# A change to a kernel

A Trainium2 kernel in Tile. Each change is traced through the code before it is run; then its result is given, and at the end why.

## The inputs

From the reference program:

~~~python
kernel_name = 'mk_adaln_d1_jaxref_r4_b07c2d'
_drawn_inputs = setup_inputs
def setup_inputs(seed: int=0):
    np.random.seed(seed)
    _w = jnp.asarray
    def _L0_attn_setup():
        import jax, jax.numpy as jnp
        import numpy as np
        B, P, D = (8, 256, 256)
        H, N = (16, 64)
        key = jax.random.key(seed)
        k1, k2, k3 = jax.random.split(key, 3)
        inputs = jax.random.normal(k1, (B, P, D), dtype=jnp.float32)
        w_qkv = jax.random.normal(k2, (H, 3, D, N), dtype=jnp.float32) * 0.05
        w_o = jax.random.normal(k3, (N * H, D), dtype=jnp.float32) * 0.05
        return {'inputs': inputs, 'w_qkv': w_qkv, 'w_o': w_o}
    _L0_attn_in = _L0_attn_setup()
    def _L0_ffn_setup():
        import jax, jax.numpy as jnp
        import numpy as np
        B, S, HID, DFF, E, K = (4, 512, 256, 1024, 8, 512)
        key = jax.random.key(seed)
        ks = jax.random.split(key, 4)
        sc_h = 1.0 / np.sqrt(HID)
        sc_f = 1.0 / np.sqrt(DFF)
        return {'x': jax.random.normal(ks[0], (B, S, HID), jnp.float32), 'router_w': jax.random.normal(ks[1], (HID, E), jnp.float32) * sc_h, 'router_b': jnp.zeros((E,), jnp.float32), 'w1': jax.random.normal(ks[2], (E, HID, DFF), jnp.float32) * sc_h, 'b1': jnp.zeros((E, DFF), jnp.float32), 'w2': jax.random.normal(ks[3], (E, DFF, HID), jnp.float32) * sc_f, 'b2': jnp.zeros((E, HID), jnp.float32)}
    _L0_ffn_in = _L0_ffn_setup()
    _L0_c = _w((lambda *s: np.random.randn(*s).astype(np.float32) * 0.05)(8, 256))
    _L0_wmod = _w((lambda *s: np.random.randn(*s).astype(np.float32) * 0.05)(256, 6 * 256) * 256 ** (-0.5))
    _d = {'L0_attn_inputs': _L0_attn_in['inputs'], 'L0_attn_w_qkv': _L0_attn_in['w_qkv'], 'L0_attn_w_o': _L0_attn_in['w_o'], 'L0_ffn_router_w': _L0_ffn_in['router_w'], 'L0_ffn_router_b': _L0_ffn_in['router_b'], 'L0_ffn_w1': _L0_ffn_in['w1'], 'L0_ffn_b1': _L0_ffn_in['b1'], 'L0_ffn_w2': _L0_ffn_in['w2'], 'L0_ffn_b2': _L0_ffn_in['b2'], 'L0_c': _L0_c, 'L0_wmod': _L0_wmod}
    _x0 = _d['L0_attn_inputs']
    _d['L0_attn_inputs'] = jax.random.normal(jax.random.fold_in(jax.random.key(seed), 1), (8, 1024, 256), dtype=_x0.dtype)
    del _x0
    return _d
def setup_inputs(seed=0):
    import zlib
    import numpy as np
    out = dict(_drawn_inputs(seed))
    spreads = {'L0_ffn_router_b': (0.0, 2.0), 'L0_ffn_b1': (0.0, 2.0), 'L0_ffn_b2': (0.0, 2.0)}
    factors = {'L0_attn_w_qkv': 3.036, 'L0_attn_w_o': 3.014}
    for name, (base, spread) in spreads.items():
        noise = np.random.default_rng([zlib.crc32(name.encode()), seed]).standard_normal(out[name].shape)
        drawn = base * np.exp(spread * noise) if base else spread * noise
        out[name] = jnp.asarray(drawn.astype(out[name].dtype))
    for name, factor in factors.items():
        out[name] = (out[name] * factor).astype(out[name].dtype)
    return out
~~~

## The kernel

This version passes the check below. Parts that the changes do not touch are left out, as marked.

~~~python
from contextlib import ExitStack
import concourse.bass as bass
import concourse.tile as tile
from concourse import mybir
from concourse._compat import with_exitstack
from concourse.masks import make_identity, make_upper_triangular
F32 = mybir.dt.float32
BF16 = mybir.dt.bfloat16
I32 = mybir.dt.int32
AF = mybir.ActivationFunctionType
ALU = mybir.AluOpType
AX = mybir.AxisListType
PSUM = bass.MemoryType.PSUM
DRAM = bass.MemoryType.DRAM
P = 128
EPS = 1e-5
@with_exitstack
def adaln_block(
    ctx: ExitStack,
    tc: tile.TileContext,
    x: bass.AP,
    w_qkv: bass.AP,
    w_o: bass.AP,
    router_w: bass.AP,
    router_b: bass.AP,
    w1: bass.AP,
    b1: bass.AP,
    w2: bass.AP,
    b2: bass.AP,
    c: bass.AP,
    wmod: bass.AP,
    out: bass.AP,
):
    nc = tc.nc
    B, S, D = x.shape
    H, _, _, N = w_qkv.shape
    E, _, F = w1.shape
    K = 512
    KC = D // P
# ... lines 40 to 46 stand in the diff
    scale = 1.0 / N**0.5
    const = ctx.enter_context(tc.tile_pool(name="const", bufs=1))
    dram = ctx.enter_context(tc.tile_pool(name="dram", bufs=1, space=DRAM))
    ident = const.tile([P, P], F32, name="ident")
    make_identity(nc, ident)
    ones = const.tile([P, P], F32, name="ones")
    nc.gpsimd.memset(ones, 1.0)
    mhalf = const.tile([P, 1], F32, name="mhalf")
# ... lines 55 to 62 stand in the diff
    modT = const.tile([P, 2 * KC, B], F32, name="modT")
    mod_d = dram.tile([B, 3 * D], F32, name="mod_d")
    gb_d = dram.tile([B, D], F32, name="gb_d")
    rows_d = dram.tile([B * S, ROW], F32, name="rows_d")
    with tc.tile_pool(name="setup", bufs=1) as sp, tc.tile_pool(
        name="setup_ps", bufs=2, space=PSUM
    ) as spp:
        wm = sp.tile([P, KC, 6 * D], F32, name="wm")
        nc.sync.dma_start(wm, wmod.rearrange("(k p) m -> p k m", p=P))
        c_sb = sp.tile([B, D], F32, name="c_sb")
        nc.scalar.dma_start(c_sb, c)
        sig = sp.tile([B, D], F32, name="sig")
        nc.scalar.activation(sig, c_sb, AF.Exp, scale=-1.0)
        nc.vector.tensor_scalar_add(sig, sig, 1.0)
        nc.vector.reciprocal(sig, sig)
        silu = sp.tile([B, D], F32, name="silu")
        nc.vector.tensor_mul(silu, c_sb, sig)
        sT = sp.tile([P, KC, B], F32, name="sT")
        for k in range(KC):
            pt = spp.tile([P, B], F32, tag="small", name=f"pt{k}")
            nc.tensor.transpose(pt, silu[:, k * P : (k + 1) * P], ident[:B, :B])
            nc.vector.tensor_copy(sT[:, k, :], pt)
        for m in range(2 * KC):
            pm = spp.tile([P, B], F32, tag="small", name=f"pm{m}")
            for k in range(KC):
                nc.tensor.matmul(
                    pm, wm[:, k, m * P : (m + 1) * P], sT[:, k, :],
                    start=(k == 0), stop=(k == KC - 1),
                )
            nc.vector.tensor_scalar_add(modT[:, m, :], pm, 1.0 if m >= KC else 0.0)
        mrow = sp.tile([B, 4 * D], F32, name="mrow")
        for h in range(2):
            pr = spp.tile([B, 2 * D], F32, tag="row", name=f"pr{h}")
            for k in range(KC):
                nc.tensor.matmul(
                    pr, sT[:, k, :], wm[:, k, (2 + 2 * h) * D : (4 + 2 * h) * D],
                    start=(k == 0), stop=(k == KC - 1),
                )
            nc.vector.tensor_copy(mrow[:, 2 * h * D : (2 * h + 2) * D], pr)
        nc.vector.tensor_scalar_add(mrow[:, 2 * D : 3 * D], mrow[:, 2 * D : 3 * D], 1.0)
        for i in (0, 3):
            g = mrow[:, i * D : (i + 1) * D]
            sign = sp.tile([B, D], F32, name=f"sign{i}")
            nc.vector.tensor_scalar(sign, g, 0.0, 2.0, op0=ALU.is_ge, op1=ALU.mult)
            size = sp.tile([B, D], F32, name=f"size{i}")
            nc.vector.scalar_tensor_tensor(size, g, -1.0, g, op0=ALU.mult, op1=ALU.max)
            nc.vector.tensor_scalar_max(size, size, 0.25)
# ... lines 110 to 336 stand in the diff
        w1_sb = wts.tile([P, KC, F], F32, tag="w1", name=f"w1_{e}")
        nc.sync.dma_start(w1_sb, w1[e].rearrange("(k p) f -> p k f", p=P))
        w2_sb = wts.tile([P, FC, D], F32, tag="w2", name=f"w2_{e}")
        nc.scalar.dma_start(w2_sb, w2[e].rearrange("(f p) d -> p f d", p=P))
        b2_sb = wts.tile([1, D], F32, tag="b2", name=f"b2_{e}")
        nc.sync.dma_start(b2_sb, b2[e : e + 1, :])
        ex_w[e] = w1_sb, w2_sb, b2_sb
    load_expert(0)
    load_expert(1)
    rt = ctx.enter_context(tc.tile_pool(name="route", bufs=1))
    lo = rt.tile([P, E, NTT], F32, name="lo")
    ids = rt.tile([P, E, NTT, 2 * KT], BF16, name="ids")
    iota_lo = rt.tile([P, P], F32, name="iota_lo")
    with tc.tile_pool(name="search", bufs=2) as se, tc.tile_pool(
        name="pos", bufs=1
    ) as po_, tc.tile_pool(name="se_ps", bufs=2, space=PSUM) as sps, tc.tile_pool(
        name="pos_ps", bufs=1, space=PSUM
    ) as pps:
        iota_i = po_.tile([P, P], I32, name="iota_i")
        nc.gpsimd.iota(iota_i, pattern=[[1, P]], base=0, channel_multiplier=0)
        nc.vector.tensor_copy(iota_lo, iota_i)
        part_i = po_.tile([P, 1], I32, name="part_i")
        nc.gpsimd.iota(part_i, pattern=[[0, 1]], base=0, channel_multiplier=1)
        part = po_.tile([P, 1], F32, name="part")
        nc.vector.tensor_copy(part, part_i)
        tile_i = po_.tile([P, E, NTT], I32, name="tile_i")
        nc.gpsimd.iota(tile_i, pattern=[[0, E], [1, NTT]], base=0, channel_multiplier=0)
        tile_no = po_.tile([P, E, NTT], F32, name="tile_no")
        nc.vector.tensor_copy(tile_no, tile_i)
        before = po_.tile([P, P], F32, name="before")
        make_upper_triangular(nc, before, 1.0, diag=False)
        thr = po_.tile([P, E], I32, name="thr")
        nc.vector.memset(thr, 0)
        for bit in range(29, -1, -1):
            cand = se.tile([P, E], I32, tag="cand", name=f"cand{bit}")
            nc.vector.tensor_scalar(cand, thr, 1 << bit, None, op0=ALU.bitwise_or)
            above = se.tile([P, E, NTT], F32, tag="above", name=f"above{bit}")
            nc.vector.tensor_tensor(
                above, scores,
                cand.bitcast(F32).unsqueeze(2).to_broadcast([P, E, NTT]), ALU.is_ge,
            )
            cnt = se.tile([P, E], F32, tag="cnt", name=f"cnt{bit}")
            nc.vector.tensor_reduce(cnt, above, AX.X, ALU.add)
            pc = sps.tile([P, E], F32, tag="pc", name=f"pc{bit}")
            nc.tensor.matmul(pc, ones, cnt, start=True, stop=True)
            keep = se.tile([P, E], I32, tag="keep", name=f"keep{bit}")
            nc.vector.tensor_scalar(
                keep, pc, float(K), float(1 << bit), op0=ALU.is_ge, op1=ALU.mult
            )
            nc.vector.tensor_tensor(thr, thr, keep, ALU.bitwise_or)
        thr_b = thr.bitcast(F32).unsqueeze(2).to_broadcast([P, E, NTT])
        mask = po_.tile([P, 2, E, NTT], F32, name="mask")
        gt, eq = mask[:, 0], mask[:, 1]
        nc.vector.tensor_tensor(gt, scores, thr_b, ALU.is_gt)
        nc.vector.tensor_tensor(eq, scores, thr_b, ALU.is_equal)
        p_in = pps.tile([P, 2, E * NTT], F32, name="p_in")
        p_tot = pps.tile([P, 2, E * NTT], F32, name="p_tot")
        for i in range(2):
            m = mask[:, i].rearrange("p e t -> p (e t)")
            nc.tensor.matmul(p_tot[:, i, :], ones, m, start=True, stop=True)
            nc.tensor.matmul(p_in[:, i, :], before, m, start=True, stop=True)
        run = po_.tile([P, 2 * E, NTT], F32, name="run0")
        tot = p_tot.rearrange("p i (e t) -> p (i e) t", t=NTT)
        nc.vector.tensor_copy(run, tot)
        step = 1
        while step < NTT:
            nxt = po_.tile([P, 2 * E, NTT], F32, name=f"run{step}", tag=f"run{step.bit_length() % 2}")
            nc.vector.tensor_copy(nxt[:, :, :step], run[:, :, :step])
            nc.vector.tensor_add(nxt[:, :, step:], run[:, :, step:], run[:, :, : NTT - step])
            run, step = nxt, 2 * step
        pos = po_.tile([P, 2 * E, NTT], F32, name="pos")
        nc.vector.tensor_sub(pos, run, tot)
        nc.vector.tensor_add(
            pos, pos, p_in.rearrange("p i (e t) -> p (i e) t", t=NTT)
        )
        n_gt = run[:, :E, NTT - 1 :].to_broadcast([P, E, NTT])
        nc.vector.tensor_add(pos[:, E:], pos[:, E:], n_gt)
        slot = po_.tile([P, E, NTT], F32, name="slot")
        far = po_.tile([P, E, NTT], F32, name="far")
        nc.vector.tensor_add(far, gt, eq)
        nc.vector.tensor_scalar(far, far, -16384.0, 16384.0, op0=ALU.mult, op1=ALU.add)
        nc.vector.tensor_mul(slot, pos[:, :E], gt)
        nc.vector.tensor_add(slot, slot, far)
        nc.vector.tensor_mul(far, pos[:, E:], eq)
        nc.vector.tensor_add(slot, slot, far)
        hi = po_.tile([P, E, NTT], F32, name="hi")
        nc.vector.tensor_single_scalar(hi, slot, float(P), op=ALU.is_ge)
        for i in range(2, KT):
            nc.vector.scalar_tensor_tensor(
                hi, slot, float(i * P), hi, op0=ALU.is_ge, op1=ALU.add
            )
        nc.vector.scalar_tensor_tensor(lo, hi, -float(P), slot, op0=ALU.mult, op1=ALU.add)
        for i in range(KT):
            nc.vector.scalar_tensor_tensor(
                ids[:, :, :, i], hi, float(i), tile_no, op0=ALU.is_equal, op1=ALU.mult
            )
            nc.vector.tensor_scalar(
                ids[:, :, :, KT + i], hi, float(i), part, op0=ALU.is_equal, op1=ALU.mult
            )
    G = 16
    ew = ctx.enter_context(tc.tile_pool(name="ework", bufs=2))
    ps_ids = ctx.enter_context(tc.tile_pool(name="ps_ids", bufs=1, space=PSUM))
    ps_x = ctx.enter_context(tc.tile_pool(name="ps_x", bufs=2, space=PSUM))
    ps_h = ctx.enter_context(tc.tile_pool(name="ps_h", bufs=3, space=PSUM))
    ps_o = ctx.enter_context(tc.tile_pool(name="ps_o", bufs=2, space=PSUM))
    out_rows = out.rearrange("b s d -> (b s) d")
    chosen = {}
    def choose(e):
        pi = ps_ids.tile([P, 2 * KT], F32, tag="pi", name=f"pi{e}")
        for g in range(NTT // G):
            hot = ew.tile([P, G, P], BF16, tag="hot", name=f"hot{e}_{g}")
            nc.vector.tensor_tensor(
                hot,
                iota_lo.unsqueeze(1).to_broadcast([P, G, P]),
                lo[:, e, g * G : (g + 1) * G].unsqueeze(2).to_broadcast([P, G, P]),
# ... lines 452 to 459 left out
        parts = ew.tile([P, 2 * KT], F32, tag="parts", name=f"parts{e}")
        nc.vector.tensor_copy(parts, pi)
        tok = ew.tile([P, KT], I32, tag="tok", name=f"tok{e}")
        nc.vector.scalar_tensor_tensor(
            tok, parts[:, :KT], float(P), parts[:, KT:], op0=ALU.mult, op1=ALU.add
        )
        bat = ew.tile([P, KT], I32, tag="bat", name=f"bat{e}")
        nc.vector.tensor_single_scalar(
            bat, tok, S.bit_length() - 1, op=ALU.arith_shift_right
        )
        rows, gbs = [], []
        for j in range(KT):
            row = ew.tile([P, ROW], F32, tag=f"row{j}", name=f"erow{e}_{j}")
            nc.gpsimd.indirect_dma_start(
                out=row, out_offset=None, in_=rows_d,
                in_offset=bass.IndirectOffsetOnAxis(ap=tok[:, j : j + 1], axis=0),
            )
            gb = ew.tile([P, D], F32, tag=f"gb{j}", name=f"gb{e}_{j}")
# ... lines 478 to 481 left out
            rows.append(row)
            gbs.append(gb)
        chosen[e] = tok, rows, gbs
    def expert(e):
        tok, rows, gbs = chosen.pop(e)
        w1_sb, w2_sb, b2_sb = ex_w.pop(e)
        xT = ew.tile([P, KC, K], F32, tag="xT", name=f"xT{e}")
        for k in range(KC):
            px = ps_x.tile([P, K], F32, tag="px", name=f"px{e}_{k}")
            for j in range(KT):
                nc.tensor.transpose(
                    px[:, j * P : (j + 1) * P], rows[j][:, k * P : (k + 1) * P], ident
# ... lines 494 to 496 left out
        for f in range(FC):
            ph = ps_h.tile([P, K], F32, tag="ph", name=f"ph{e}_{f}")
            for k in range(KC):
                nc.tensor.matmul(
                    ph, w1_sb[:, k, f * P : (f + 1) * P], xT[:, k, :],
                    start=(k == 0), stop=(k == KC - 1),
                )
            nc.scalar.activation(h1[:, f, :], ph, AF.Relu, bias=b1_sb[:, e, f : f + 1])
        for j in range(KT):
            po = ps_o.tile([P, D], F32, tag="po", name=f"peo{e}_{j}")
            for f in range(FC):
                nc.tensor.matmul(
                    po, h1[:, f, j * P : (j + 1) * P], w2_sb[:, f, :],
                    start=(f == 0), stop=False,
                )
            nc.tensor.matmul(po, ones[:1, :], b2_sb, start=False, stop=True)
            eo = ew.tile([P, D], F32, tag="eo", name=f"eo{e}_{j}", bufs=4)
            nc.vector.scalar_tensor_tensor(
                eo, po, rows[j][:, D + e : D + e + 1], gbs[j], op0=ALU.mult, op1=ALU.mult
            )
            nc.gpsimd.indirect_dma_start(
                out=out_rows,
                out_offset=bass.IndirectOffsetOnAxis(ap=tok[:, j : j + 1], axis=0),
                in_=eo, in_offset=None, compute_op=ALU.add,
            )
    choose(0)
    for e in range(E):
        if e + 1 < E:
            choose(e + 1)
        expert(e)
        if e + 2 < E:
# ... lines 528 to 533 left out
def kernel(**inputs):
# ... lines 535 to 540 left out
    arrays, args = {}, []
    for name in _INS:
        a = _np.ascontiguousarray(inputs[name])
        arrays[f"in_{name}_dram"] = a
        args.append(nc.dram_tensor(f"in_{name}_dram", a.shape, _mybir.dt.from_np(a.dtype), kind="ExternalInput").ap())
    for i, (shape, dtype) in enumerate(_OUTS):
        dt = _mybir.dt.from_np(_np.dtype(dtype))
        args.append(nc.dram_tensor(f"out_{i}_dram", shape, dt, kind="ExternalOutput").ap())
    with _tile.TileContext(nc) as tc:
        adaln_block(tc, *args)
# ... lines 551 to 553 left out
~~~

## The check

Each version is built for the chip and then run in the instruction-level simulator with its race detector on. The run must end, and the outputs must be finite and agree with the reference within bounds. A version can fail by a data race, a semaphore race, a deadlock, NaN or inf, wrong values, a read of memory that it has not written, or a refusal by the build. The simulator fills memory that was never written with NaN and refuses most reads of bytes that still belong to an earlier tile. Tile gives a tile its slot at its first write; tiles of one tag take their slots in the order in which the code first writes them, while other ready work may be reordered; a deadlock over slots is found when the kernel is built. The race detector takes semaphore waits and drains, with what follows from them, as order. Queue order serves between TensorE's matmuls and transposes, except in the row-tile case below; on another engine it does not order a compute instruction's write after an earlier compute instruction's read, whatever the distance. It also counts as data races, when nothing orders them, two engines on one PSUM bank and 32-partition quadrant, reads included; two matmuls from different row tiles of one tiling mode into one bank and quadrant; and two Pool instructions in which different Q7 cores both read or both write the same 16 partitions, the cores being counted from each operand's start partition. A wait on an engine's compute instruction covers its earlier compute instructions. Most reads of SBUF or PSUM bytes last written under another tensor's name are refused, padding included.

## Change 1, to the kernel above

~~~diff
--- before.py
+++ after.py
@@ -40,7 +40,7 @@
     NT = S // P
     NTT = B * NT
     NP = H // 2
-    QB = 256
+    QB = 512
     FC = F // P
     KT = K // P
     ROW = D + E
@@ -55,8 +55,14 @@
     nc.gpsimd.memset(mhalf, -0.5)
     rw = const.tile([P, KC, E], F32, name="rw")
     nc.sync.dma_start(rw, router_w.rearrange("(k p) e -> p k e", p=P))
-    rb = const.tile([1, E], F32, name="rb")
-    nc.sync.dma_start(rb, router_b.rearrange("(o e) -> o e", o=1))
+    rb = const.tile([P, E], F32, name="rb")
+    nc.sync.dma_start(rb, router_b.rearrange("(o e) -> o e", o=1).to_broadcast([P, E]))
+    ident_b = const.tile([P, P], BF16, name="ident_b")
+    nc.vector.tensor_copy(ident_b, ident)
+    three = const.tile([P, P], BF16, name="three")
+    nc.vector.memset(three, 0.0)
+    for j in range(2):
+        nc.vector.memset(three[j * N : j * N + 3, :], 1.0)
     b1_sb = const.tile([P, E, FC], F32, name="b1_sb")
     nc.sync.dma_start(b1_sb, b1.rearrange("e (f p) -> p e f", p=P))
     scores = const.tile([P, E, NTT], F32, name="scores")
@@ -110,227 +116,395 @@
             nc.vector.scalar_tensor_tensor(g, sign, -1.0, size, op0=ALU.add, op1=ALU.mult)
         nc.sync.dma_start(mod_d, mrow[:, : 3 * D])
         nc.sync.dma_start(gb_d, mrow[:, 3 * D :])
-    def rstd_of(pool, mv, name):
-        ve = pool.tile([P, 1], F32, tag="ve", name=f"ve_{name}")
-        nc.gpsimd.tensor_scalar(ve, mv[:, 1:2], EPS, 1.0, op0=ALU.add, op1=ALU.mult)
-        rs = pool.tile([P, 1], F32, tag="rs", name=f"rs_{name}")
-        nc.gpsimd.tensor_tensor(rs, ve, mhalf, ALU.pow)
+    def rstd_of(pool, mv, n, name):
+        ve = pool.tile([P, n], F32, tag="ve", name=f"ve_{name}")
+        nc.gpsimd.tensor_scalar(ve, mv[:, :, 1], EPS, 1.0, op0=ALU.add, op1=ALU.mult)
+        rs = pool.tile([P, n], F32, tag="rs", name=f"rs_{name}")
+        nc.gpsimd.tensor_tensor(rs, ve, mhalf[:, :1].to_broadcast([P, n]), ALU.pow)
         return rs
-    def normed(pool, src, name):
-        st = pool.tile([P, nc.vector.BN_STATS_DIM], F32, tag="st", name=f"st_{name}")
-        nc.vector.bn_stats(st, src)
-        mv = pool.tile([P, nc.vector.BN_AGGR_DIM], F32, tag="mv", name=f"mv_{name}")
-        nc.vector.bn_aggr(mv, st)
-        rs = rstd_of(pool, mv, name)
-        xn = pool.tile([P, D], F32, tag="xn", name=f"xn_{name}")
+    def stats_of(pool, src, n, name):
+        mv = pool.tile([P, n, nc.vector.BN_AGGR_DIM], F32, tag="mv", name=f"mv_{name}")
+        for i in range(n):
+            st = pool.tile([P, nc.vector.BN_STATS_DIM], F32, tag="st", name=f"st_{name}_{i}")
+            nc.vector.bn_stats(st, src[:, i, :])
+            nc.vector.bn_aggr(mv[:, i, :], st)
+        return mv
+    NSU = B * NP * 2
+    LEAD = 5
+    attn = ExitStack()
+    wp = attn.enter_context(tc.tile_pool(name="wts", bufs=1))
+    work = attn.enter_context(tc.tile_pool(name="work", bufs=2))
+    small = attn.enter_context(tc.tile_pool(name="small", bufs=4))
+    ps_s = attn.enter_context(tc.tile_pool(name="ps_s", bufs=3, space=PSUM))
+    ps_av = attn.enter_context(tc.tile_pool(name="ps_av", bufs=1, space=PSUM))
+    ps_m = attn.enter_context(tc.tile_pool(name="ps_m", bufs=1, space=PSUM))
+    wq = wp.tile([P, KC, 3, H, N], F32, name="wq")
+    wo = wp.tile([P, NP, D], F32, name="wo")
+    parts_of = [wp.tile([P, 4, 2, N], BF16, name=f"parts{i}") for i in range(2)]
+    for t in parts_of:
+        nc.vector.memset(t, 0.0)
+    for a in (2, 1, 0):
+        for k in range(KC):
+            nc.scalar.dma_start(
+                wq[:, k, a],
+                w_qkv[:, a, k * P : (k + 1) * P, :].rearrange("h p n -> p h n"),
+            )
+    nc.scalar.dma_start(wo, w_o.rearrange("(i p) d -> p i d", p=P))
+    hTs, mods, qks, vs, oTs = {}, {}, {}, {}, {}
+    maxima, rows_of, probs, sums, avs = {}, {}, {}, {}, {}
+    steps = {}
+    def at(g, where, f, *args):
+        steps.setdefault((g, where), []).append((f, args))
+    def run(g, where):
+        for f, args in steps.pop((g, where), ()):
+            f(*args)
+    ln_x = {}
+    def ln_load(b, t):
+        ln_x[b, t] = small.tile([P, 2, D], F32, tag="lnx", name=f"lnx{b}_{t}", bufs=3)
+        nc.sync.dma_start(
+            ln_x[b, t], x[b, 2 * t * P : (2 * t + 2) * P, :].rearrange("(i p) d -> p i d", p=P)
+        )
+    def ln_stats(b, t):
+        xt = ln_x[b, t]
+        mv = stats_of(small, xt, 2, f"a{b}_{t}")
+        rs = rstd_of(small, mv, 2, f"a{b}_{t}")
+        ln_x[b, t] = xt, mv, rs
+    def ln_norm(b, t):
+        xt, mv, rs = ln_x[b, t]
+        for i in range(2):
+            nc.vector.tensor_scalar(
+                xt[:, i, :], xt[:, i, :], mv[:, i, 0:1], rs[:, i : i + 1],
+                op0=ALU.subtract, op1=ALU.mult,
+            )
+    def ln_out(b, t):
+        if t == 0:
+            hTs[b] = work.tile([P, KC, S], F32, tag="hT", name=f"hT{b}")
+        xt = ln_x.pop((b, t))[0]
+        pt = ps_m.tile([P, KC, 2 * P], F32, tag="mm", name=f"ptx{b}_{t}")
+        for k in range(KC):
+            for i in range(2):
+                for m in range(2):
+                    c0 = k * P + m * N
+                    nc.tensor.matmul(
+                        pt[m * N : (m + 1) * N, k, i * P : (i + 1) * P],
+                        xt[:, i, c0 : c0 + N], ident, start=True, stop=True,
+                    )
+        for k in range(KC):
+            nc.vector.tensor_scalar(
+                hTs[b][:, k, 2 * t * P : (2 * t + 2) * P], pt[:, k, :],
+                modT[:, KC + k, b : b + 1], modT[:, k, b : b + 1],
+                op0=ALU.mult, op1=ALU.add,
+            )
+    def ln_task(b, t, g):
+        at(g - 3, "load", ln_load, b, t)
+        at(g - 1, "pre", ln_stats, b, t)
+        at(g, "pre", ln_norm, b, t)
+        at(g, "m2", ln_out, b, t)
+    def qk_task(b, p, i):
+        a, half = (1, i) if i < 2 else (0, i - 2)
+        if half == 0:
+            qks[b, p, a] = work.tile([P, S], F32, tag="qk"[a], name=f"qk{a}_{b}_{p}")
+        pq = ps_m.tile([P, 512], F32, tag="mm", name=f"pq{b}_{p}_{i}")
+        sl = slice(half * 512, half * 512 + 512)
+        for k in range(KC):
+            for m in range(2):
+                nc.tensor.matmul(
+                    pq[m * N : (m + 1) * N, :], wq[:, k, a, 2 * p + m, :], hTs[b][:, k, sl],
+                    start=(k == 0), stop=(k == KC - 1),
+                )
+        if a == 0:
+            nc.scalar.mul(qks[b, p, a][:, sl], pq, scale)
+        else:
+            nc.scalar.copy(qks[b, p, a][:, sl], pq)
+    def v_task(b, g, t):
+        if t == 0:
+            vs[b, g] = work.tile([P, NT, 4 * N], F32, tag="v", name=f"v{b}_{g}")
+        pv = ps_m.tile([P, 2, 4 * N], F32, tag="mm", name=f"pv{b}_{g}_{t}")
+        for i in range(2):
+            for k in range(KC):
+                for m in range(2):
+                    t0 = (2 * t + i) * P + m * N
+                    nc.tensor.matmul(
+                        pv[m * N : (m + 1) * N, i, :], hTs[b][:, k, t0 : t0 + N],
+                        wq[:, k, 2, 4 * g : 4 * g + 4, :],
+                        start=(k == 0), stop=(k == KC - 1),
+                    )
+        nc.scalar.copy(vs[b, g][:, 2 * t : 2 * t + 2, :], pv)
+    def unit(u):
+        return u // (2 * NP), u // 2 % NP, u % 2
+    def max_mm(u, t, half):
+        b, p, h = unit(u)
+        qt, kt = qks[b, p, 0], qks[b, p, 1]
+        ps = ps_s.tile([P, 2, 512], F32, tag="s", name=f"sm{u}_{t}_{half}")
+        for j in range(2):
+            r = slice(j * N, (j + 1) * N)
+            q0 = h * QB + t * P
+            nc.tensor.matmul(
+                ps[:, j, :], qt[r, q0 : q0 + P], kt[r, half * 512 : half * 512 + 512],
+                start=True, stop=True,
+            )
+        return ps
+    def max_of(u, t, half, ps):
+        if t == 0 and half == 0:
+            maxima[u] = small.tile([P, 4, 2, 2], F32, tag="nmp", name=f"nmp{u}")
+        nc.vector.tensor_reduce(maxima[u][:, t, half, :], ps, AX.X, ALU.max, negate=True)
+    def split_max(u):
+        nmp = maxima.pop(u)
+        nm = small.tile([P, 4, 2], F32, tag="nm", name=f"nm{u}")
+        nc.vector.tensor_tensor(nm, nmp[:, :, 0, :], nmp[:, :, 1, :], ALU.min)
+        part = [parts_of[u % 2][:, :, :, i] for i in range(3)]
+        rest = small.tile([P, 4, 2], F32, tag="rest", name=f"rest{u}")
+        nc.vector.tensor_copy(part[0], nm)
+        nc.vector.tensor_sub(rest, nm, part[0])
+        nc.vector.tensor_copy(part[1], rest)
+        nc.vector.tensor_sub(part[2], rest, part[1])
+    def max_rows(u):
+        pn = ps_m.tile([P, QB], BF16, tag="mm", name=f"pn{u}")
+        for t in range(4):
+            for j in range(2):
+                nc.tensor.transpose(
+                    pn[j * N : (j + 1) * N, t * P : (t + 1) * P],
+                    parts_of[u % 2][:, t, j, :], ident_b,
+                )
+        rows_of[u] = work.tile([P, QB], BF16, tag="nr", name=f"nr{u}")
+        nc.scalar.copy(rows_of[u], pn)
+    def exp_mm(u, c):
+        b, p, h = unit(u)
+        qt, kt = qks[b, p, 0], qks[b, p, 1]
+        ps = ps_s.tile([P, 2, QB], F32, tag="s", name=f"se{u}_{c}")
+        rs = [slice(j * N, (j + 1) * N) for j in range(2)]
+        for j, r in enumerate(rs):
+            nc.tensor.matmul(
+                ps[:, j, :], kt[r, c * P : (c + 1) * P], qt[r, h * QB : (h + 1) * QB],
+                start=True, stop=False,
+            )
+        for j, r in enumerate(rs):
+            nc.tensor.matmul(
+                ps[:, j, :], three[r, :], rows_of[u][r, :], start=False, stop=True
+            )
+        return ps
+    def exp_of(u, c, ps):
+        probs[u, c] = work.tile([P, 2, QB], F32, tag="p", name=f"p{u}_{c}", bufs=8)
+        nc.scalar.activation(probs[u, c], ps, AF.Exp)
+    def values_mm(u, c):
+        b, p, h = unit(u)
+        if c == 0:
+            avs[u] = ps_av.tile([P, QB], F32, tag="av", name=f"av{u}")
+        v, pT = vs[b, p // 2], probs[u, c]
+        for j in range(2):
+            hh = 2 * (p % 2) + j
+            nc.tensor.matmul(
+                avs[u][j * N : (j + 1) * N, :], v[:, c, hh * N : (hh + 1) * N], pT[:, j, :],
+                start=(c == 0), stop=(c == NT - 1),
+            )
+    def values_out(u):
+        b, p, h = unit(u)
+        if h == 0:
+            oTs[b, p] = work.tile([P, S], F32, tag="oT", name=f"oT{b}_{p}", bufs=10)
+        nc.scalar.copy(oTs[b, p][:, h * QB : (h + 1) * QB], avs.pop(u))
+    def add_up(u, i):
+        pts = [probs.pop((u, 2 * i + k)) for k in range(2)]
+        if i % 2 == 0:
+            acc = work.tile([P, 2, QB], F32, tag="acc", name=f"acc{u}_{i}", bufs=3)
+            nc.gpsimd.tensor_tensor(acc, pts[0], pts[1], ALU.add)
+            sums.setdefault(u, []).append(acc)
+        else:
+            acc = sums[u][-1]
+            for pt in pts:
+                nc.gpsimd.tensor_tensor(acc, acc, pt, ALU.add)
+    den_d, rden_d = {}, {}
+    def den_out(u):
+        b, p, h = unit(u)
+        pd = ps_m.tile([P, QB], F32, tag="mm", name=f"pd{u}")
+        for i, acc in enumerate(sums.pop(u)):
+            for j in range(2):
+                nc.tensor.matmul(
+                    pd[j * N : (j + 1) * N, :], ones[:, :N], acc[:, j, :],
+                    start=(i == 0), stop=(i == 1),
+                )
+        den = small.tile([P, QB], F32, tag="den", name=f"den{u}", bufs=2)
+        nc.scalar.copy(den, pd)
+        if h == 0:
+            den_d[b, p] = dram.tile([2, S], F32, name=f"den_d{b}_{p}")
+        nc.sync.dma_start(den_d[b, p][:, h * QB : (h + 1) * QB], den[::N, :])
+    dens = {}
+    def den_load(b, p):
+        dens[b, p] = small.tile([P, 2 * S // P], F32, tag="dq", name=f"dq{b}_{p}", bufs=2)
+        nc.sync.dma_start(
+            dens[b, p], den_d.pop((b, p)).rearrange("j s -> (j s)").rearrange("(p c) -> p c", p=P)
+        )
+    def den_inv(b, p):
+        nc.vector.reciprocal(dens[b, p], dens[b, p])
+        rd = dram.tile([2, S], F32, name=f"rden_d{b}_{p}")
+        nc.sync.dma_start(
+            rd.rearrange("j s -> (j s)").rearrange("(p c) -> p c", p=P), dens.pop((b, p))
+        )
+        rden_d[b, p] = rd
+    def den_spread(b, p):
+        dens[b, p] = work.tile([P, S], F32, tag="rb", name=f"rb{b}_{p}", bufs=1)
+        rd = rden_d.pop((b, p))
+        for j in range(2):
+            nc.sync.dma_start(
+                dens[b, p][j * N : (j + 1) * N, :], rd[j : j + 1, :].to_broadcast([N, S])
+            )
+    def den_mul(b, p):
+        nc.vector.tensor_mul(oTs[b, p], oTs[b, p], dens.pop((b, p)))
+    o_x, o_h = {}, {}
+    def out_load(b, t):
+        if t == 0:
+            mods[b] = work.tile([P, 3, D], F32, tag="mod", name=f"mod{b}", bufs=1)
+            nc.sync.dma_start(
+                mods[b].rearrange("p m d -> p (m d)"),
+                mod_d[b : b + 1, :].to_broadcast([P, 3 * D]),
+            )
+        o_x[b, t] = small.tile([P, 1, D], F32, tag="ox", name=f"ox{b}_{t}", bufs=4)
+        nc.sync.dma_start(o_x[b, t][:, 0, :], x[b, t * P : (t + 1) * P, :])
+    def out_proj(pool, b, t):
+        n = f"{b}_{t}"
+        po = pool.tile([P, D], F32, tag="mm", name=f"po{n}")
+        for p in range(NP):
+            for m in range(2):
+                t0 = t * P + m * N
+                nc.tensor.matmul(
+                    po[m * N : (m + 1) * N, :], oTs[b, p][:, t0 : t0 + N], wo[:, p, :],
+                    start=(p == 0), stop=(p == NP - 1),
+                )
+        x1 = o_x[b, t]
+        tmp = small.tile([P, D], F32, tag="at", name=f"at{n}", bufs=2)
+        nc.vector.tensor_mul(tmp, po, mods[b][:, 0, :])
+        nc.vector.tensor_add(x1[:, 0, :], x1[:, 0, :], tmp)
+        nc.sync.dma_start(out[b, t * P : (t + 1) * P, :], x1[:, 0, :])
+        mv = stats_of(small, x1, 1, f"b{n}")
+        o_h[b, t] = mv, rstd_of(small, mv, 1, f"b{n}")
+    def out_norm(b, t):
+        n = f"{b}_{t}"
+        mv, rs = o_h[b, t]
+        x1 = o_x.pop((b, t))[:, 0, :]
+        row = small.tile([P, ROW], F32, tag="row", name=f"row{n}", bufs=8)
+        h2 = row[:, :D]
         nc.vector.tensor_scalar(
-            xn, src, mv[:, 0:1], rs, op0=ALU.subtract, op1=ALU.mult
+            h2, x1, mv[:, 0, 0:1], rs, op0=ALU.subtract, op1=ALU.mult
         )
-        return xn
-    with tc.tile_pool(name="wts", bufs=1) as wp, tc.tile_pool(
-        name="work", bufs=2
-    ) as work, tc.tile_pool(name="small", bufs=4) as small, tc.tile_pool(
-        name="ps_s", bufs=2, space=PSUM
-    ) as ps_s, tc.tile_pool(name="ps_t", bufs=2, space=PSUM) as ps_t, tc.tile_pool(
-        name="ps_1", bufs=1, space=PSUM
-    ) as ps_1:
-        wq = wp.tile([P, KC, 3, H, N], F32, name="wq")
-        wo = wp.tile([P, NP, D], F32, name="wo")
-        xs, hTs, mods = {}, {}, {}
-        def load_batch(b):
-            xs[b] = work.tile([P, NT, D], F32, tag="x", name=f"x{b}")
-            nc.sync.dma_start(xs[b], x[b].rearrange("(t p) d -> p t d", p=P))
-        load_batch(0)
-        for a in range(3):
+        nc.gpsimd.tensor_mul(h2, h2, mods[b][:, 2, :])
+        nc.gpsimd.tensor_add(h2, h2, mods[b][:, 1, :])
+        o_h[b, t] = row
+    def out_turn(pool, b, t):
+        n = f"{b}_{t}"
+        pt = pool.tile([P, 2, KC, P], F32, tag="mm", name=f"pth{n}")
+        for i in range(2):
+            h2 = o_h[b, t + i]
             for k in range(KC):
-                nc.sync.dma_start(
-                    wq[:, k, a],
-                    w_qkv[:, a, k * P : (k + 1) * P, :].rearrange("h p n -> p h n"),
-                )
-        nc.sync.dma_start(wo, w_o.rearrange("(i p) d -> p i d", p=P))
-        def ln_task(b, t):
-            if t == 0:
-                hTs[b] = work.tile([P, KC, S], F32, tag="hT", name=f"hT{b}")
-            xn = normed(small, xs[b][:, t, :], f"a{b}_{t}")
-            pt = ps_1.tile([P, KC, P], F32, tag="mm", name=f"ptx{b}_{t}")
-            for k in range(KC):
-                nc.tensor.transpose(pt[:, k, :], xn[:, k * P : (k + 1) * P], ident)
-            for k in range(KC):
-                nc.vector.tensor_scalar(
-                    hTs[b][:, k, t * P : (t + 1) * P], pt[:, k, :],
-                    modT[:, KC + k, b : b + 1], modT[:, k, b : b + 1],
-                    op0=ALU.mult, op1=ALU.add,
-                )
-        qks, vs = {}, {}
-        def qk_task(b, p, i):
-            a, half = divmod(i, 2)
-            if half == 0:
-                qks[b, p, a] = work.tile([P, S], F32, tag="qk"[a], name=f"qk{a}_{b}_{p}")
-            pq = ps_1.tile([P, 512], F32, tag="mm", name=f"pq{b}_{p}_{i}")
-            sl = slice(half * 512, half * 512 + 512)
-            for k in range(KC):
-                nc.tensor.matmul(
-                    pq, wq[:, k, a, 2 * p : 2 * p + 2, :], hTs[b][:, k, sl],
-                    start=(k == 0), stop=(k == KC - 1),
-                )
-            if a == 0:
-                nc.scalar.mul(qks[b, p, a][:, sl], pq, scale)
-            else:
-                nc.scalar.copy(qks[b, p, a][:, sl], pq)
-        def v_task(b, g, t):
-            if t == 0:
-                vs[b, g] = work.tile([P, NT, 4 * N], F32, tag="v", name=f"v{b}_{g}")
-            pv = ps_1.tile([P, 4 * N], F32, tag="mm", name=f"pv{b}_{g}_{t}")
-            for k in range(KC):
-                nc.tensor.matmul(
-                    pv, hTs[b][:, k, t * P : (t + 1) * P], wq[:, k, 2, 4 * g : 4 * g + 4, :],
-                    start=(k == 0), stop=(k == KC - 1),
-                )
-            nc.vector.tensor_copy(vs[b, g][:, t, :], pv)
-        units = [(b, p, q) for b in range(B) for p in range(NP) for q in range(NT)]
-        probs, pTs, oTs = {}, {}, {}
-        def scores_of(u):
-            b, p, q = units[u]
-            qt, kt = qks[b, p, 0], qks[b, p, 1]
-            pss = [
-                ps_s.tile([P, S], F32, tag="s", name=f"s{u}_{j}") for j in range(2)
-            ]
-            for half in range(S // 512):
-                for j in range(2):
-                    r = slice(j * N, (j + 1) * N)
-                    sl = slice(half * 512, half * 512 + 512)
+                for m in range(2):
+                    c0 = k * P + m * N
                     nc.tensor.matmul(
-                        pss[j][:, sl], qt[r, q * P : (q + 1) * P], kt[r, sl],
+                        pt[m * N : (m + 1) * N, i, k, :], h2[:, c0 : c0 + N], ident,
                         start=True, stop=True,
                     )
-            for j in range(2):
-                nm = small.tile([P, 1], F32, tag="nm", name=f"nm{u}_{j}")
-                nc.vector.tensor_reduce(nm, pss[j], AX.X, ALU.max, negate=True)
-                pr = work.tile([P, S], F32, tag="p", name=f"p{u}_{j}", bufs=4)
-                den = small.tile([P, 1], F32, tag="den", name=f"den{u}_{j}")
-                nc.scalar.activation(pr, pss[j], AF.Exp, bias=nm, accum_out=den)
-                rden = small.tile([P, 1], F32, tag="rden", name=f"rden{u}_{j}")
-                nc.vector.reciprocal(rden, den)
-                nc.gpsimd.tensor_scalar(pr, pr, rden, 1.0, op0=ALU.mult, op1=ALU.mult)
-                probs[u, j] = pr
-        def transposed(u):
-            b, p, q = units[u]
-            blk, col = divmod(q * P, QB)
-            for j in range(2):
-                if col == 0:
-                    pTs[b, p, blk, j] = work.tile(
-                        [P, NT, QB], F32, tag="pT", name=f"pT{u}_{j}", bufs=4
+        h2T = small.tile([P, 2, KC, P], F32, tag="h2T", name=f"h2T{n}", bufs=1)
+        nc.scalar.copy(h2T, pt)
+        o_x[b, t] = h2T
+    def out_route(pool, b, t):
+        n = f"{b}_{t}"
+        h2T = o_x.pop((b, t))
+        pl = pool.tile([P, 2, E], F32, tag="mm", name=f"pl{n}")
+        for i in range(2):
+            for k in range(KC):
+                for m in range(2):
+                    nc.tensor.matmul(
+                        pl[m * N : (m + 1) * N, i, :], h2T[:, i, k, m * N : (m + 1) * N],
+                        rw[:, k, :], start=(k == 0), stop=(k == KC - 1),
                     )
-                pT, pr = pTs[b, p, blk, j], probs.pop((u, j))
-                for g in range(NT // 4):
-                    pt = ps_t.tile([P, 4, P], F32, tag="t", name=f"t{u}_{j}_{g}")
-                    for i in range(4):
-                        kc = 4 * g + i
-                        nc.tensor.transpose(pt[:, i, :], pr[:, kc * P : (kc + 1) * P], ident)
-                    dst = pT[:, 4 * g : 4 * g + 4, col : col + P]
-                    if g % 2 == 0:
-                        nc.vector.tensor_copy(dst, pt)
-                    else:
-                        nc.scalar.copy(dst, pt)
-        def values_of(u):
-            b, p, q = units[u]
-            blk = q * P // QB
-            if blk == 0:
-                oTs[b, p] = work.tile([P, S], F32, tag="oT", name=f"oT{b}_{p}", bufs=10)
-            pa = ps_1.tile([P, QB], F32, tag="av", name=f"av{u}")
-            pT = [pTs.pop((b, p, blk, j)) for j in range(2)]
-            v = vs[b, p // 2]
-            for kc in range(NT):
-                for j in range(2):
-                    h = 2 * (p % 2) + j
-                    nc.tensor.matmul(
-                        pa[j * N : (j + 1) * N, :], v[:, kc, h * N : (h + 1) * N],
-                        pT[j][:, kc, :],
-                        start=(kc == 0), stop=(kc == NT - 1),
-                    )
-            nc.vector.tensor_copy(oTs[b, p][:, blk * QB : (blk + 1) * QB], pa)
-        def out_task(b, t):
-            if t == 0:
-                mods[b] = work.tile([P, 3, D], F32, tag="mod", name=f"mod{b}")
-                nc.sync.dma_start(
-                    mods[b].rearrange("p m d -> p (m d)"),
-                    mod_d[b : b + 1, :].to_broadcast([P, 3 * D]),
-                )
-            ga, sb, cb = (mods[b][:, i, :] for i in range(3))
-            tt, n = b * NT + t, f"{b}_{t}"
-            po = ps_1.tile([P, D], F32, tag="mm", name=f"po{n}")
-            for p in range(NP):
-                nc.tensor.matmul(
-                    po, oTs[b, p][:, t * P : (t + 1) * P], wo[:, p, :],
-                    start=(p == 0), stop=(p == NP - 1),
-                )
-            x1 = xs[b][:, t, :]
-            at = small.tile([P, D], F32, tag="at", name=f"at{n}", bufs=2)
-            nc.vector.tensor_mul(at, po, ga)
-            nc.vector.tensor_add(x1, x1, at)
-            nc.sync.dma_start(out[b, t * P : (t + 1) * P, :], x1)
-            xn = normed(small, x1, f"b{n}")
-            row = small.tile([P, ROW], F32, tag="row", name=f"row{n}", bufs=2)
-            h2 = row[:, :D]
-            nc.gpsimd.tensor_mul(h2, xn, cb)
-            nc.gpsimd.tensor_add(h2, h2, sb)
-            pt = ps_1.tile([P, KC, P], F32, tag="mm", name=f"pth{n}")
-            for k in range(KC):
-                nc.tensor.transpose(pt[:, k, :], h2[:, k * P : (k + 1) * P], ident)
-            h2T = small.tile([P, KC, P], F32, tag="h2T", name=f"h2T{n}", bufs=2)
-            nc.scalar.copy(h2T, pt)
-            pl = ps_1.tile([P, E], F32, tag="mm", name=f"pl{n}")
-            for k in range(KC):
-                nc.tensor.matmul(pl, h2T[:, k, :], rw[:, k, :], start=(k == 0), stop=False)
-            nc.tensor.matmul(pl, ones[:1, :], rb, start=False, stop=True)
-            nm = small.tile([P, 1], F32, tag="rnm", name=f"rnm{n}")
-            nc.vector.tensor_reduce(nm, pl, AX.X, ALU.max, negate=True)
-            ex = small.tile([P, E], F32, tag="ex", name=f"ex{n}")
-            den = small.tile([P, 1], F32, tag="rden2", name=f"rd{n}")
-            nc.scalar.activation(ex, pl, AF.Exp, bias=nm, accum_out=den)
-            nc.vector.reciprocal(den, den)
-            nc.vector.tensor_scalar_mul(row[:, D:], ex, den)
-            nc.gpsimd.tensor_copy(scores[:, :, tt], row[:, D:])
-            nc.sync.dma_start(rows_d[tt * P : (tt + 1) * P, :], row)
-        tasks = {}
-        def at_unit(u, f, *args):
-            tasks.setdefault(u, []).append((f, args))
-        for b in range(B):
-            for p in range(NP):
-                u0 = (b * NP + p) * NT
-                nb, np_ = (b, p + 1) if p + 1 < NP else (b + 1, 0)
-                if nb < B:
-                    for i in range(4):
-                        at_unit(u0 + 2 * i, qk_task, nb, np_, i)
-                vb, vg = (b, p // 2 + 1) if p // 2 + 1 < NP // 2 else (b + 1, 0)
-                if vb < B:
-                    for i in range(4):
-                        at_unit(u0 + 2 * i + 1, v_task, vb, vg, 4 * (p % 2) + i)
-                if b + 1 < B and p in (3, 4):
-                    for i in range(4):
-                        at_unit(u0 + 2 * i + 1, ln_task, b + 1, 4 * (p - 3) + i)
-            if b:
-                for t in range(NT):
-                    at_unit(b * NP * NT + 2 + t, out_task, b - 1, t)
-            if b + 1 < B:
-                at_unit(b * NP * NT + 2 * NT, load_batch, b + 1)
-        for t in range(NT):
-            ln_task(0, t)
-        for i in range(4):
-            qk_task(0, 0, i)
-        for t in range(NT):
-            v_task(0, 0, t)
-        for u in range(len(units) + 2):
-            if u < len(units):
-                scores_of(u)
-            for f, args in tasks.get(u, ()):
-                f(*args)
-            if u >= 2 and (units[u - 2][2] + 1) * P % QB == 0:
-                values_of(u - 2)
-            if 1 <= u <= len(units):
-                transposed(u - 1)
-        for t in range(NT):
-            out_task(B - 1, t)
+        lg = small.tile([P, 2, E], F32, tag="lg", name=f"lg{n}")
+        nc.vector.tensor_add(lg, pl, rb.unsqueeze(1).to_broadcast([P, 2, E]))
+        nm = small.tile([P, 2], F32, tag="rnm", name=f"rnm{n}")
+        nc.vector.tensor_reduce(nm, lg, AX.X, ALU.max, negate=True)
+        ex = small.tile([P, 2, E], F32, tag="ex", name=f"ex{n}")
+        for i in range(2):
+            nc.scalar.activation(ex[:, i, :], lg[:, i, :], AF.Exp, bias=nm[:, i : i + 1])
+        o_x[b, t] = ex
+    def out_score(b, t):
+        n, tt = f"{b}_{t}", b * NT + t
+        ex = o_x.pop((b, t))
+        den = small.tile([P, 2], F32, tag="rden2", name=f"rd{n}")
+        nc.vector.tensor_reduce(den, ex, AX.X, ALU.add)
+        nc.vector.reciprocal(den, den)
+        for i in range(2):
+            row = o_h.pop((b, t + i))
+            nc.vector.tensor_scalar_mul(row[:, D:], ex[:, i, :], den[:, i : i + 1])
+            nc.gpsimd.tensor_copy(scores[:, :, tt + i], row[:, D:])
+            nc.sync.dma_start(rows_d[(tt + i) * P : (tt + i + 1) * P, :], row)
+    taken = set()
+    def free_slot(g):
+        while g in taken or g % 8 in (2, 6):
+            g += 1
+        taken.add(g)
+        return g
+    for t in range(NT // 2):
+        ln_task(0, t, -20 + t)
+    for b in range(B):
+        for p in range(NP):
+            P0 = 8 * (b * NP + p)
+            for i, g in enumerate((-8, -7, -6, -2)):
+                at(P0 + g, "m1", qk_task, b, p, i)
+            if p % 2 == 0:
+                for t, g in enumerate((-12, -11, -4, -3)):
+                    at(P0 + g, "m1", v_task, b, p // 2, t)
+            at(P0 + 11, "load", den_load, b, p)
+            at(P0 + 12, "pre", den_inv, b, p)
+            at(P0 + 13, "load", den_spread, b, p)
+            at(P0 + 14, "pre", den_mul, b, p)
+        if b + 1 < B:
+            g0 = 64 * (b + 1) + 7
+            last = {}
+            for t in range(NT):
+                g = free_slot(g0 if t == 0 else last[t - 1] + 2)
+                last[t] = g
+                at(g - 3, "load", out_load, b, t)
+                at(g, "m2", out_proj, ps_m, b, t)
+                at(g + 1, "pre", out_norm, b, t)
+            for t in range(0, NT, 2):
+                g = free_slot(last[t + 1] + 3)
+                at(g, "m2", out_turn, ps_m, b, t)
+                g = free_slot(g + 1)
+                at(g, "m2", out_route, ps_m, b, t)
+                at(g + 1, "pre", out_score, b, t)
+            for t in range(NT // 2):
+                ln_task(b + 1, t, free_slot(64 * b + 20 if b == 0 else 64 * b + 32))
+    for u in range(NSU):
+        at(4 * u - 1, "m1", max_rows, u)
+        at(4 * u + 6, "m2", den_out, u)
+    with tc.manual_schedule():
+        for g in range(-24, 4 * NSU + 8):
+            u, gm = divmod(g, 4)
+            w, wm = divmod(g + LEAD, 4)
+            run(g, "load")
+            run(g, "pre")
+            for i in range(2):
+                if 0 <= u < NSU:
+                    exp_of(u, 2 * gm + i, exp_mm(u, 2 * gm + i))
+                if 0 <= w < NSU:
+                    max_of(w, wm, i, max_mm(w, wm, i))
+            if 0 <= w < NSU and wm == 3:
+                split_max(w)
+            u1, gm1 = divmod(g - 1, 4)
+            run(g, "m1")
+            if 0 <= u1 < NSU:
+                for i in range(2):
+                    values_mm(u1, 2 * gm1 + i)
+                if gm1 == 3:
+                    values_out(u1)
+                add_up(u1, gm1)
+            run(g, "m2")
+    assert not steps, sorted(steps)
+    for t in range(NT):
+        out_load(B - 1, t)
+        out_proj(ps_m, B - 1, t)
+        out_norm(B - 1, t)
+        if t % 2:
+            out_turn(ps_m, B - 1, t - 1)
+            out_route(ps_m, B - 1, t - 1)
+            out_score(B - 1, t - 1)
+    attn.close()
     wts = ctx.enter_context(tc.tile_pool(name="ewts", bufs=2))
     ex_w = {}
     def load_expert(e):
~~~

### Trace

1. Hunks in order.
 - `QB` goes from 256 to 512.
 - `rb` becomes `[P, E]` by a broadcast DMA; `ident_b` and `three` (BF16) are new, with rows 0-2 and 64-66 of `three` set to 1.
 - `rstd_of` and `stats_of` take n rows at once.
 - Attention is rewritten as steps keyed `(g, where)`, run in a loop under `tc.manual_schedule()`.
 - PSUM pools are `ps_s` 3 x 2 banks, `ps_av` 1 and `ps_m` 1.
 - SBUF tags: `hT`, `q`, `k`, `v`, `nr` x2; `p` x8; `oT` x10; `acc` x3; `rb`, `mod` x1; `lnx` x3; `ox` x4; `row` x8; `h2T` x1; others small.
 - New DRAM tiles are `den_d*` and `rden_d*`.
 - The last batch's output runs after the loop, and `attn.close()` precedes the expert pools.

2. Sizes: B=8, S=1024, D=256, KC=2, NP=8, NT=8, NSU=128, LEAD=5. PSUM is 6+1+1 = 8 banks. `pt` in `ln_out` is 2x256 fp32, `pv` 2x256, `pth` 2x2x128: one bank each. Full, and it fits.

3. SBUF bytes per partition.
 - const: 512+512+32+64+32+256+256+256+2048+128 = 4096.
 - wts: 24576+8192+2048 = 34816.
 - work: hT, q+k and v at 16384 each, nr 2048, p 32768, oT 40960, acc 12288, rb 4096, mod 3072 = 144384.
 - small: lnx 6144, ox 4096, at 2048, row 8448, h2T 2048, den 4096, and 1920 for the little tags at 32-byte padding = 28800.
 The sum is 212096. The Trainium skill puts the usable part at about 208 KiB, so about 700 bytes remain.

4. Could row tiles collide in PSUM? In `exp_mm` and `max_mm`, head j uses rows `r` = 64j..64j+63 and writes `ps[:, j, :]`, which is 512 fp32 and so a whole bank. Head 0 and head 1 never share a bank. The second matmul, `three[r, :]` with `rows_of[u][r, :]`, keeps the same rows and bank. The remaining pairs (`pt`, `pq`, `pv`, `pn`, `avs[u]`, `pd`, `po`, `pl`) use all 128 rows and separate column halves.

5. Accumulation flags: `pv` finishes k=0,1 for i=0 before i=1 starts in the same bank. The Trainium skill says `first_mm` clears written-bits and not data, so the finished i=0 columns stay. The `pd` and `po` groups in the two halves lie in different quadrants.

6. Are all rows of `rows_of` written? `parts_of` is zeroed in full, and columns 0-2 are then set by `split_max`. `max_rows` transposes all 64 columns for each j into `pn`, BF16 to BF16, with 128 unit-step elements. Rows 3-63 are zero and match zeros in `three`. The three parts sum to the negated maximum to about fp32 precision, and an approximate shift cancels against the denominator anyway. No NaN source here.

7. Denominator: for P0 = 8(bNP+p), `den_out` runs at P0+6 and P0+10, load at +11, inverse at +12, spread at +13, `den_mul` at +14. `values_out` for h=1 is at P0+8. Both halves are written before `den_load`. `den[::N, :]` steps partitions through dim 0 of a DMA. `acc` has at most three live: (u,0), (u,1) and (u+1,0) at 4u+5; (u+1,1) at 4u+7 follows `den_out(u)` at 4u+6.

8. Q, K, V: `k` is written at P0-8 and -7, `q` at -6 and -2. The first `max_mm` is at P0-5 and needs k and half of q; h=1 begins at P0-1. The pair's old slots are last read at P0-9. `v` is written at -12, -11, -4, -3, its old slot last read at P0-16. `hT` for batch b+1 comes near 64b+32 and is wanted at 64b+52. `mod`, `ox` and `row` also free in time: the fifth `ox` load at relative 12 follows the norm at 8.

9. `oT`, ten slots. A tile is first written by `values_out` with h=0 at g = 4u+4. Batch 0 takes eight. (1,0) is u=16, g=68; (1,1) is u=18, g=76; both take the spares. (1,2) is u=20: `gm1 == 3` at g-1=83, so g=84. It is the eleventh tile and needs a batch-0 slot.

10. When is a batch-0 slot free? Every `out_proj(0, t)` reads `oTs[b, p]` for all eight p. `g0` = 71 and each next is `last[t - 1] + 2`: 71, 73, 75, 77, 79, 81, 83, 85. None has g%8 equal to 2 or 6 and `taken` is empty at that time, so no shift occurs. The last reader is at g=85, in "m2". Thus the write at g=84 needs a release that appears later in the code.

11. Does PE reach that reader without the ScalarE copy? In code order, no.
 - `nc.scalar.copy(oTs[b, p]..., avs.pop(u))` at g=84 waits for the slot, and ScalarE is strict FIFO in the Trainium skill.
 - At g=85 `values_mm(21, 0)` precedes "m2" and starts a new `av` tile; `ps_av` has one buffer, still held for the blocked copy.
 - `out_turn(0, 2)` sits at g=84 "m2" (71+2*3=77, plus 3 is 80; 80 and 81 are taken, 82 is excluded, 83 is taken, so 84). Its `nc.scalar.copy(h2T, pt)` is also behind the blocked copy and holds the sole `ps_m` slot.
 - `exp_of` at g=85 is behind it too, so `ps_s` runs out at the second `max_mm`.
 PE then never issues `out_proj(0, 7)`. ScalarE waits for PE and PE for ScalarE.

12. Could reordering escape it? If other ready work were moved ahead of the blocked copy, `h2T` and the projection could proceed, since neither needs `oT(1,2)`. The loop is under `tc.manual_schedule()`, whose name and hand-placed steps indicate that code order is kept; its definition is not printed.

13. Remaining places: steps end at g=518 against the loop's 519, so the assert holds. Pool operands all start at partition 0. The tail runs after the loop with no new `oT`. `run` is rebound to a tile later, after its use as a function.

14. Weighing: space, PSUM and values close. The one fault is the ten-slot `oT` at g=84 against its last reader at g=85, which in code order is a cycle on every run. The forecast is a deadlock found at build, with doubt only about how strictly the manual schedule keeps order.

Verdict before the run: it deadlocks (chance of passing: 27 in 100).

### Result

The version deadlocked.

~~~text
DeadlockException: Deadlock detected!
Tile oT1_2_4380 (needed by I-4381, InstTensorCopy from kernel.py::304) is waiting for a slot of tag 'oT' of pool 'work' (bufs=10); all of that tag's slots are held by oT0_0_599, oT0_1_934, oT0_2_1304, oT0_3_1718, oT0_4_2058, oT0_5_2397, oT0_6_2737, oT0_7_3076, oT1_0_3420, oT1_1_3866.
Tile pv1_2_1_4420 (needed by I-4421, InstMatmult from kernel.py::227) is waiting for a slot of tag 'mm' of pool 'ps_m' (bufs=1); all of that tag's slots are held by pth0_2_4384.
If the tiles on a line above must be live at the same time, raise bufs= for their tag or give some of them another tag.
  line 723, in kernel: with _tile.TileContext(nc) as tc:
~~~

## Trying a fix

Steps 9 to 11 found this: `oT1_2_4380` waits on ten held slots, and `pv1_2_1_4420` on `pth0_2_4384`, whose evacuation is behind it. An eleventh `oT` costs 4096 bytes against about 700 left, so the fix tried here puts the last `out_proj` before g=84; the spacing passed to `free_slot` decides that.

~~~diff
--- before.py
+++ after.py
@@ -458,5 +458,5 @@
             last = {}
             for t in range(NT):
-                g = free_slot(g0 if t == 0 else last[t - 1] + 2)
+                g = free_slot(g0 if t == 0 else last[t - 1] + 1)
                 last[t] = g
                 at(g - 3, "load", out_load, b, t)
~~~

Projections move to 71, 72, 73, 75, 76, 77, 79, 80, so all readers of batch 0's `oT` precede g=84; later batches repeat this 64 steps on. The fifth to eighth `ox` loads at 73, 74, 76, 77 follow norms at 72, 73, 74, 76. Turns and routes alternate at 81, 83, 84, 85, 87, 88, 89, 91, so the one `h2T` suffices. The risk is a later, hidden fault in values, races or space. Chance of passing: 77 in 100.

The patched version passed the check.

The run confirms that the build gets past the slot wait and that the check finds no further fault; nothing was run on a chip. The patch cures the deadlock for the check, with ten `oT` slots and the manual schedule kept. It gives up the free step between projections, so they and the turns and routes stand closer together in the code. No other printed place shows the same slip.

## Why change 1 failed

The rule is that a slot frees only after the last reader of its tile, so under a kept code order that reader must not wait, through any tag, on the write that takes the slot; it follows from the message and the code order. Before the change, the last `out_task` of a batch ran at unit 64b+9, and the first write of the next batch's third `oT` tile came at unit 64b+19, so the same ten slots sufficed.

On a chip. The build stops while the instructions are being ordered, so no program exists and nothing reaches a chip.

The trace in hindsight. Steps 9 and 10 decided it, and step 11 drew the right conclusion from them.

Step 11 is false where it says "`ps_s` runs out at the second `max_mm`". At that point two exp tiles are held, and the first max tile's slot is released by VectorE. The message lists no wait on tag `s`, and TensorE got past to `pv1_2_1`, which comes later in the code. Step 11 also missed that `v_task(1, 2, 1)` blocks before `values_mm(21, 0)`. Step 8 is off for b=0: there `ln_task` starts from `64 * b + 20`, so batch 1 takes g = 20, 21, 23 and 24 and not about 32, which is still ahead of 52.

Step 12 rested on a guess from the name `manual_schedule`, whose definition is not printed; the result shows that no reordering escaped the cycle. The patched version passed with only the placement of the steps changed, which bears out that the order was the fault.

To carry over. When a hand-placed schedule gives a tag fewer slots than two generations of tiles, compare the step of the first write that reuses a slot with the step of the old tile's last reader. Then check whether anything ahead of that reader on its engine waits, through another tag, on the blocked write.
